# A change to a kernel

A Trainium2 kernel in Tile. Each change is traced through the code before it is run; then its result is given, and at the end why.

## The inputs

The reference program's inputs, by name, type and shape:

~~~text
L0_attn_x: float32 [8, 1024, 512]
L0_attn_norm_g: float32 [512]
L0_attn_norm_b: float32 [512]
L0_attn_Wq: float32 [512, 1024]
L0_attn_Wkv: float32 [512, 2048]
L0_attn_q_scale: float32 [64]
L0_attn_k_scale: float32 [64]
L0_attn_null_kv: float32 [16, 4, 64]
L0_attn_Wout: float32 [1024, 512]
L0_ffn_attn_mask: bool [2048, 2048]
L0_ffn_Wg: float32 [512, 16]
L0_ffn_Wq: float32 [16, 512, 64]
L0_ffn_bq: float32 [16, 64]
L0_ffn_Wkv: float32 [16, 512, 128]
L0_ffn_bkv: float32 [16, 128]
L0_ffn_Wo: float32 [16, 64, 512]
L0_ffn_bo: float32 [512]
L0_ffn_ln_g: float32 [512]
L0_ffn_ln_b: float32 [512]
~~~

## The kernel

This version passes the check below. Parts that the changes do not touch are left out, as marked.

~~~python
import collections
import math
import numpy as np
import concourse.bass as bass
import concourse.tile as tile
from concourse import mybir
from concourse._compat import with_exitstack
F32 = mybir.dt.float32
F16 = mybir.dt.float16
BF16 = mybir.dt.bfloat16
AF = mybir.ActivationFunctionType
ALU = mybir.AluOpType
AX = mybir.AxisListType
PSUM = bass.MemoryType.PSUM
DRAM = bass.MemoryType.DRAM
EPS = 1e-5
H = 16
DH = 64
N = 1024
D = 512
# ... lines 21 to 27 stand in the diff
SN = 32.0
# ... lines 29 to 35 stand in the diff
FLAG = 6.0
FPER = 2.0
LPREV = 1.0
NLAST = 5
LDUE = 13.0
LPER = 0.3
NLEAD = 4.0
RDUE = 6.0
NWAIT = 4
SMB = 4
# ... lines 46 to 58 stand in the diff
def _slopes():
    start = 2.0 ** (-2.0 ** (-(math.log2(H) - 3)))
    return np.array([start * start**i for i in range(H)], dtype=np.float32)
def shape_constants():
    tok = np.arange(N)
    kaug = np.zeros((64, N), np.float32)
    qaug = np.zeros((H, 17, N), np.float32)
    s = _slopes() * np.float32(256.0)
    hi = s.astype(np.float16).astype(np.float32)
    lo = s - hi
    for r in range(NQB):
        for half in range(2):
            row = 47 + 2 * r + half
            kaug[row] = (tok - 128 * r) / 16.0
            qaug[:, row - 47] = np.where(tok[None, :] // 128 == r, (lo if half else hi)[:, None], 0.0)
    kaug[63] = SK
    nbias = (hi + lo)[None, :, None] * ((np.array([-2, -1])[None] - 128 * np.arange(NQB)[:, None]) / 16.0)[:, None]
# ... lines 76 to 111 left out
class Event:
    def __init__(self):
        self.t, self.waiting = None, []
# ... lines 115 to 120 left out
        self.waiting = collections.deque()
    def give(self, tile, t):
        self.given[id(tile)] = t
        while self.taken and id(self.taken[0]) in self.given:
            self.free.append(self.given.pop(id(self.taken.popleft())))
        while self.waiting and self.free:
            task = self.waiting.popleft()
            self.m.resume(task, self.take(task))
    def take(self, task):
        task.floor = max(task.floor, self.free.popleft())
# ... lines 131 to 139 left out
    waiting = ()
    def __init__(self, banks, name, cap):
        self.banks, self.name, self.cap, self.held = banks, name, cap, 0
# ... lines 143 to 151 left out
        task.floor = max(task.floor, got[0])
# ... lines 153 to 156 left out
    def give(self, tile, t):
        self.held -= 1
        self.banks.idle.append((t, self.banks.index.pop(id(tile))))
class Task:
    def __init__(self, gen, due, now, last, seq):
        self.gen, self.due, self.now, self.last, self.seq = gen, due, now, last, seq
        self.floor = 0.0
    def at(self):
        return max(self.floor, self.now + LATENCY[self.last])
class Machine:
# ... lines 167 to 170 left out
        self.cur = None
    def spawn(self, gen, due=None):
        c = self.cur
        self.seq += 1
        self.alive += 1
        task = Task(gen, c.due if due is None else due, c.now if c else 0.0, c.last if c else None, self.seq)
        self.resume(task, None)
        self.cur = c
        return task
    def at(self):
        return self.cur.at()
    def set(self, ev, t=None):
        c = self.cur
        ev.t = c.at() if t is None else t
        for task in ev.waiting:
            task.floor = max(task.floor, ev.t)
            self.resume(task, None)
        self.cur = c
    def give(self, ring, tile):
        c = self.cur
        ring.give(tile, c.at())
        self.cur = c
    def resume(self, task, value):
        self.cur = task
        while True:
# ... lines 196 to 201 left out
            if isinstance(want, Event):
                if want.t is None:
                    want.waiting.append(task)
                    return
                task.floor = max(task.floor, want.t)
            elif isinstance(want, Ring):
                if want.waiting or not want.free:
                    want.waiting.append(task)
# ... lines 210 to 236 left out
    def run(self):
        while self.alive:
            best = None
            for e in ENGINES:
                f, pick = self.free[e], None
                for o in self.asked[e]:
                    start = max(f, o.want[2])
                    ring = o.want[3]
                    if ring:
                        if ring.waiting or not ring.free:
# ... lines 247 to 250 left out
                    key = (start, o.due, o.seq)
# ... lines 252 to 256 left out
            engine, cost, _, ring = task.want
            for o in engine.split("|"):
                self.asked[o].remove(task)
            if isinstance(cost, tuple) and e != "sp":
                cost = cost[engine.split("|").index(e)]
# ... lines 262 to 268 left out
            value = ring.take(task) if ring else e
            task.last, task.floor = e, 0.0
            self.resume(task, value)
@with_exitstack
def attention_block(ctx, tc, x, norm_g, norm_b, Wq, Wkv, q_scale, k_scale, null_kv, Wout, ln_g, ln_b,
                    kaug, nbias, qaug, pick, out):
    nc = InOrder(tc, ["tensor", "scalar", "vector", "gpsimd", "sync"])
    B = x.shape[0]
    NT, NS = B * NQB, B * H
    const = ctx.enter_context(tc.tile_pool(name="const", bufs=1))
    sb = ctx.enter_context(tc.tile_pool(name="sb", bufs=1))
    sm = ctx.enter_context(tc.tile_pool(name="sm", bufs=SMB))
    dr = ctx.enter_context(tc.tile_pool(name="dr", bufs=1, space=DRAM))
    ps = ctx.enter_context(tc.tile_pool(name="ps", bufs=2, space=PSUM))
    m = Machine()
    def fl(ap):
        return ap.rearrange("p a b -> p (a b)")
    def pe(n):
        return max(27.0, n / 2.4) + 3.0
    def act(n, psum=False):
        return n * 0.833 + (52.0 if psum else 93.0)
    def dve(n):
        return n / 0.96 + 69.0
    def pool(n):
        return n * 2.1 + 148.0
    def either(n):
        return dve(n), pool(n)
    def aside(n, T=NBANK, ns=None):
# ... lines 297 to 305 stand in the diff
    banks = Banks(lambda name, i: ps.tile([128, 512], F32, name=name, tag=f"bank{i}", bufs=1), 6)
# ... lines 307 to 316 stand in the diff
        "bs": ring("bs", [128, D], F32),
        "ph": ring("ph", [128, 512], F16), "pl": ring("pl", [128, 512], F16), "pf": ring("pf", [128, 512], F32),
        "qc": ring("qc", [128, N], F16, bufs=NBUF), "ka": ring("ka", [128, N], F16, bufs=NBUF),
        "sns": ring("sns", [128, NQB, H, 2], F32, bufs=3), "m0": ring("m0", [128, NQB, H], F32, bufs=3),
        "vs": ring("vs", [128, NQB, 65], F16),
        "vt": ring("vt", [128, NQB, 258], F16),
        "tT": ring("tT", [128, 128], F16, sm, bufs=4),
    }
    nc.scalar.preload_act_table_set("natural_log_exp_and_others")
    def rows(ap, width, name):
        t = const.tile([128, width], F32, name=name)
        nc.sync.dma_start(t, ap.unsqueeze(0).to_broadcast([128, width]))
        return t
    dmask = const.tile([128, 128], BF16, name="dmask")
# ... lines 331 to 351 stand in the diff
        kss = rows(k_scale, DH, "kss")
        t = m.at()
        yield "sp", copy(1 << 18), 0.0
# ... lines 355 to 370 stand in the diff
        nc.scalar.activation(y, v, AF.Ln)
        yield "act", act(width)
        nc.scalar.activation(y, y, AF.Exp, scale=-0.5)
        t = sm.tile([128, width], F32, name=tag + "t", tag=tag + "t")
        yield "pool", pool(width)
        nc.gpsimd.tensor_tensor(t, y, y, ALU.mult)
        yield "pool", pool(width)
        nc.gpsimd.tensor_tensor(t, t, v, ALU.mult)
        yield "pool", pool(width)
        nc.gpsimd.tensor_scalar(t, t, -0.5 * gain, 1.5 * gain, ALU.mult, ALU.add)
        yield "pool", pool(width)
        nc.gpsimd.tensor_tensor(y, y, t, ALU.mult)
        return y
    def on_engine(e):
        return nc.vector if e == "dve" else nc.gpsimd
    def weight(rows_, cols, name):
        return tuple(const.tile([128, rows_ // 128, cols], F16, name=name + x) for x in "hl")
    wk, wv, wq = weight(D, 1024, "wk"), weight(D, 1024, "wv"), weight(D, 1024, "wq")
    wo = weight(1024, D, "wo")
    split = {}
    WDUE = {"k0": -50.0, "v0": -48.0, "k1": -46.0, "v1": -44.0, "q0": -42.0, "q1": -40.0, "o": -10.0}
    def weights():
        turns = 0
# ... lines 394 to 400 stand in the diff
                turns += 1
                st = yield stage
                yield "sp", copy(1 << 18), 0.0
                nc.sync.dma_start(st, src[c * 128 : (c + 1) * 128, c0 : c0 + 512])
                m.spawn(split_chunk(key, w, c, o, st, stage, st))
    def weights_q():
        for c in range(4):
            stage = R[("ot", "of", "ot")[c % 3]]
            tile_ = yield stage
            st = tile_.rearrange("p a b -> p (a b)" if c % 3 != 1 else "p q s e d -> p (q s e d)").bitcast(F32)
            yield "sp", copy(1 << 19), QLOAD
            nc.sync.dma_start(st, Wq[c * 128 : (c + 1) * 128])
# ... lines 413 to 438 stand in the diff
        small = copy(1 << 13)
        nk = sb.tile([32, DH], F32, name="nk")
        for e in range(2):
            yield "sp", small, 0.0
            nc.sync.dma_start(nk[16 * e : 16 * e + 16],
                              null_kv.rearrange("(j e) (n s) d -> s e j n d", e=2, s=2)[0, e])
        nsq = sb.tile([32, DH], F32, name="nsq")
        yield "dve", dve(64)
        nc.vector.tensor_mul(nsq, nk, nk)
        nss = sm.tile([128, 1], F32, name="nss", tag="nss", bufs=1)
        nc.vector.memset(nss, 1.0)
        yield "dve", dve(64)
        nc.vector.tensor_reduce(nss[:32], nsq, AX.X, ALU.add)
        yield "dve", dve(1)
        nc.vector.tensor_scalar_max(nss, nss, 1e-24)
        nrn = yield from rsqrt(nss, 1, 0.125 * SG, "n")
        yield consts_ready
        yield "dve", dve(64)
        nc.vector.scalar_tensor_tensor(nk, nk, nrn[:32, 0:1], qks[:32], ALU.mult, ALU.mult)
        nkf = sb.tile([32, 2, DH], F16, name="nkf")
# ... lines 459 to 461 left out
        nc.vector.tensor_tensor(nkf[:, 1], nk, nkf[:, 0], ALU.subtract)
        nkt = sb.tile([128, 2 * H], F16, name="nkt")
        yield "sp", turn(32)
        nc.sync.dma_start_transpose(nkt.unsqueeze(1), fl(nkf))
        t = m.at()
        nkb = sb.tile([128, 2, 2, NPAIR, 2], F16, name="nkb")
        nc.vector.memset(nkb, 0.0)
        for e in range(2):
            for i in range(2):
# ... lines 471 to 494 stand in the diff
            nc.scalar.activation(wn[:, c, 0], p[:, : 2 * H], AF.Copy, scale=SN / (SW * SG))
            yield "dve", dve(32)
            nc.vector.scalar_tensor_tensor(wn[:, c, 1], p[:, : 2 * H], SN / (SW * SG), wn[:, c, 0], ALU.mult,
                                           ALU.subtract)
            m.give(ring_, p)
        yield "sp", copy(1 << 17), 0.0
        nc.sync.dma_start(fl(nb), nbias.unsqueeze(0).to_broadcast([128, NQB * 2 * H]))
        m.set(null_keys)
    nkv = null_kv.rearrange("h (n s) d -> s (h n) d", s=2)
    def nulls():
        small = copy(1 << 13)
# ... lines 506 to 508 left out
        nvf = sb.tile([32, 2, 65], F16, name="nvf")
        yield "act", act(64)
        nc.scalar.activation(nvf[:, 0, 0:64], nv, AF.Copy, scale=SV)
        yield "dve", dve(64)
        nc.vector.scalar_tensor_tensor(nvf[:, 1, 0:64], nv, SV, nvf[:, 0, 0:64], ALU.mult, ALU.subtract)
        nc.vector.memset(nvf[:, 0, 64:65], 1.0)
        nc.vector.memset(nvf[:, 1, 64:65], 0.0)
        nvd = dr.tile([32, 2, 65], F16, name="nvd")
# ... lines 517 to 519 left out
        nvz = dr.tile([2, 4, NQB, 2, NPAIR, 65], F16, name="nvz")
        spare = yield R["ot"]
        zero = fl(spare)[:16, : NPAIR * 65]
        yield "dve", 300
        nc.vector.memset(zero, 0.0)
        t = m.at()
        for e in range(2):
            for part, s in ((0, 0), (1, 0), (2, 1)):
                for i in range(2):
                    yield "sp", (650, 50), t
                    nc.sync.dma_start(nvz[e, part, :, i], nvs[e, s, i].unsqueeze(0).to_broadcast([NQB, NPAIR, 65]))
            yield "sp", (650, 50), t
            nc.sync.dma_start(nvz[e, 3].rearrange("q n p d -> (q n) (p d)"), zero)
        nvr = fl(spare)[:, 1024 : 1024 + NPAIR * 65].rearrange("p (a d) -> p a d", d=65)
        yield "sp", copy(1 << 17)
        nc.sync.dma_start(nvr, nvz.rearrange("e s q n p d -> (e s q n) p d"))
        pickt = const.tile([128, NQB], F16, name="pickt")
        yield "sp", small
        nc.sync.dma_start(pickt, pick)
        t = m.at()
        for pr in range(NPAIR):
            vs = yield R["vs"]
            yield "pool", 1020, t
            nc.gpsimd.tensor_tensor(vs, nvr[:, pr].unsqueeze(1).to_broadcast([128, NQB, 65]),
                                    pickt.unsqueeze(2).to_broadcast([128, NQB, 65]), ALU.mult)
            yield "sp", (475, 370)
            nc.sync.dma_start(vsel[pr], vs)
            m.give(R["vs"], vs)
        m.give(R["ot"], spare)
        m.set(null_values)
    qscr = [dr.tile([N, H * 128], F16, name=f"qscr{b}") for b in range(B)]
    kscr = [dr.tile([N, H * 128], F16, name=f"kscr{b}") for b in range(B)]
    vscr = [dr.tile([N, H * 129], F16, name=f"vscr{b}") for b in range(B)]
    oscr = [dr.tile([N, NPAIR * 256], F16, name=f"oscr{b}") for b in range(B)]
    base = [dr.tile([N, D], F32, name=f"base{b}") for b in range(B)]
    sent = collections.Counter()
    kq_sent, v_sent = [Event() for _ in range(B)], [Event() for _ in range(B)]
    o_sent = {(b, p): Event() for b in range(B) for p in range(NPAIR)}
    base_sent = {}
    def stored(what, b, ev, count):
        sent[what, b] += 1
        if sent[what, b] == count:
# ... lines 562 to 643 stand in the diff
            on_engine(e).tensor_tensor(z, z, y, op)
        m.give(R["xt"], xt)
        yield "sp", copy(1 << 18)
        nc.sync.dma_start(base[b][rs], z)
        m.give(R["z"], z)
        base_sent[T] = Event()
        m.set(base_sent[T])
    def normed(p, floor, gain, tag, keep=None):
        ss = sm.tile([128, 8], F32, name=tag + "ss", tag=tag + "ss")
        sq = yield R["sq"]
        yield "act", act(512, True)
        nc.scalar.activation(fl(sq), p, AF.Square)
        yield "dve", dve(512)
        nc.vector.tensor_reduce(ss, sq, AX.X, ALU.add)
        m.give(R["sq"], sq)
        yield "pool", pool(8)
        nc.gpsimd.tensor_scalar(ss, ss, floor, 3.0e38, ALU.max, ALU.min)
        rn = yield from rsqrt(ss, 8, gain, tag)
        if keep is not None:
            keep.append(rn)
            m.set(keep[0])
        qn = yield R["qn"]
        yield "dve", dve(512)
        nc.vector.tensor_tensor(qn, p.rearrange("p (h d) -> p h d", d=DH), rn.unsqueeze(2).to_broadcast([128, 8, DH]),
                                ALU.mult)
        m.give(bank_of.pop(id(p)), p)
        return qn
    def low_half(T, out_, v, hi):
        e = yield aside(512, T, 1113.0)
        on_engine(e).tensor_tensor(out_, v, hi, ALU.subtract)
    q_norm = {(T, half): [Event()] for T in range(NT) for half in range(2)}
    sn_sent = [Event() for _ in range(B)]
    sn_taken = [Event() for _ in range(B)]
    sns = {}
    def evac_null(T, p):
        b, tt = divmod(T, NQB)
        if tt == 0:
            sns[b] = (yield R["sns"]), (yield R["m0"])
            m.set(sn_taken[b])
# ... lines 683 to 686 left out
        nc.scalar.activation(fl(sn[:, tt]), p[:, : 2 * H], AF.Copy, scale=8.0 * SK * SW / SN)
        yield "dve", dve(32)
        nc.vector.scalar_tensor_tensor(fl(sn[:, tt]), p[:, 2 * H : 4 * H], 8.0 * SK * SW / SN, fl(sn[:, tt]),
                                       ALU.mult, ALU.add)
        m.give(bank_of.pop(id(p)), p)
        for half in range(2):
            yield q_norm[T, half][0]
            heads = slice(8 * half, 8 * half + 8)
            e = yield aside(16, T)
            on_engine(e).tensor_tensor(sn[:, tt, heads], sn[:, tt, heads],
                                       q_norm[T, half][1].unsqueeze(2).to_broadcast([128, 8, 2]), ALU.mult)
        e = yield aside(32, T)
        on_engine(e).tensor_tensor(fl(sn[:, tt]), fl(sn[:, tt]), nb[:, tt], ALU.add)
        yield "dve", dve(32)
# ... lines 701 to 712 stand in the diff
        m.give(R["kqv"], buf)
# ... lines 714 to 720 stand in the diff
        buf = yield R["kqv"]
        qo = buf[:, 0:1024].rearrange("p (h d) -> p h d", d=128)
        yield "act", act(512)
        nc.scalar.copy(qo[:, :, 64:128], qn)
        yield from low_half(T, qo[:, :, 0:64], qn, qo[:, :, 64:128])
        m.give(R["qn"], qn)
        yield "sp", copy(1 << 18)
        nc.sync.dma_start(qscr[b][rs, half * 1024 : half * 1024 + 1024], buf[:, 0:1024])
        m.give(R["kqv"], buf)
        stored("kq", b, kq_sent[b], 4 * NQB)
# ... lines 731 to 744 stand in the diff
        m.give(R["kqv"], buf)
        stored("v", b, v_sent[b], 2 * NQB)
    groups = [("k", wk, 0, evac_k), ("v", wv, 0, evac_v), ("k", wk, 1, evac_k), ("v", wv, 1, evac_v),
              ("q", wq, 0, evac_q), ("q", wq, 1, evac_q)]
    mixed = [groups[i] for i in (0, 1, 4, 2, 3, 5)]
    bank_of = {}
    def bank(T):
        if T >= NBANK:
            return R["pj"]
        return R["any"]
    def projections():
        for T in range(NT):
            b, tt = divmod(T, NQB)
            rs = slice(tt * 128, (tt + 1) * 128)
# ... lines 759 to 766 stand in the diff
                    if c == 0:
                        ring_ = bank(T)
                        p = yield "pe", pe(512), None, ring_
                        bank_of[id(p)] = ring_
                    else:
                        yield "pe", pe(512)
                    nc.tensor.matmul(p, hi, w[0][:, c, cols], start=(c == 0), stop=False)
# ... lines 774 to 783 stand in the diff
        for T in range(NT):
# ... lines 785 to 791 stand in the diff
            for c in range(4):
# ... lines 793 to 801 stand in the diff
    qgs = [sb.tile([128, N], F16, name=f"qg{i}") for i in range(NBUF)]
    rts = [sb.tile([128, 128], F16, name=f"rt{i}") for i in range(2)]
    tfs = [sb.tile([128, 8, 2 * NQB], F16, name=f"tf{i}") for i in range(4)]
    states, vts = {}, {}
    loaded, guarded = [Event() for _ in range(NS)], [Event() for _ in range(NS)]
    scored = [Event() for _ in range(NS)]
    v_loaded = [Event() for _ in range(NS // 2)]
    def first_fill():
        for i in range(NBUF):
            yield "sp", (650, 364), 0.0
            nc.sync.dma_start(kbs[i][64:128], kaug)
        for i in range(NBUF):
# ... lines 814 to 818 left out
        for t in tfs:
            nc.gpsimd.memset(fl(t), 0.0)
        m.set(filled)
    filled = Event()
    def load_head(n):
        b, h = divmod(n, H)
        cols = slice(h * 128, h * 128 + 128)
        yield filled
        yield kq_sent[b]
        if n >= NBUF:
            yield scored[n - NBUF]
        qc = yield R["qc"]
        t = m.at()
        yield "sp", turn(1024)
        nc.sync.dma_start_transpose(qc.unsqueeze(1), qscr[b][:, cols])
        tq = m.at()
        ka = yield R["ka"]
        yield "sp", turn(1024), t
        nc.sync.dma_start_transpose(ka.unsqueeze(1), kscr[b][:, cols])
        tk = m.at()
        qg, kb = qgs[n % NBUF], kbs[n % NBUF]
# ... lines 840 to 842 left out
        nc.sync.dma_start(qg[0:64], qc[64:128])
        yield "sp", (650, 364), tk
        nc.sync.dma_start(kb[0:64], ka[0:64])
        states[n] = (ka, kb, qc, qg)
        m.set(loaded[n])
    def load_values(i):
# ... lines 849 to 859 stand in the diff
    tTs = {}
    def guards():
        for n in range(NS):
            m.cur.due = n - GLEAD
            yield loaded[n]
            b, h = divmod(n, H)
            ka, kb, qc, qg = states[n]
            yield sn_sent[b]
            sn, m0 = sns[b]
            m1 = sm.tile([128, NQB], F32, name="m1", tag="m1", bufs=4)
            mx = sm.tile([128, NQB], F32, name="mx", tag="mx", bufs=4)
            left, done = [NQB + 4], Event()
            for qb in range(NQB):
                m.cur.due = n - GLEAD + qb / NQB
                q = slice(qb * 128, (qb + 1) * 128)
                prev, after = m0[:, qb, h : h + 1], None
                end = 128 * (qb + 1)
                for c0 in range(0, end, 512):
                    w = min(512, end - c0)
                    g = yield "pe", pe(w), None, R["g"]
                    nc.tensor.matmul(g[:, :w], qg[:, q], kb[:, c0 : c0 + w], start=True, stop=True)
                    if c0 + w < end:
                        later = Event()
# ... lines 883 to 889 stand in the diff
        t = m.at()
        if after:
            yield after
            t = max(t, after.t)
        yield "dve", w / 0.96 + 138.0, t
        junk = sb.tile([128, 512], BF16, name="junk", tag="junk", bufs=2)
        nc.vector.tensor_tensor_reduce(junk[:, :w], g[:, :w], gmask[:, mo : mo + w], 1.0, prev,
                                       ALU.add, ALU.max, acc)
        m.give(R["g"], g)
        if later:
            m.set(later)
        reduced(left, done)
    def reduced(left, done):
        left[0] -= 1
        if not left[0]:
            m.set(done)
    def shift(n, sn, mx, done):
        e = n % 2
        qg = states[n][3]
        yield done
        rt = rts[n % 2]
        yield "act", act(8)
        nc.scalar.activation(rt[:, 0:NQB], mx, AF.Copy, bias=LOGSP, scale=-1.0 / SK)
        m.spawn(shift_row(qg, rt, n))
        rs = sm.tile([128, NQB], F32, name="rs", tag="rs", bufs=2)
        yield "pool", pool(8)
        nc.gpsimd.tensor_scalar(rs, rt[:, 0:NQB], SK, 0.0, ALU.mult, ALU.add)
        tn = sm.tile([128, NQB, 2], F32, name="tn", tag="tn", bufs=2)
        yield "pool", pool(16)
        nc.gpsimd.tensor_tensor(tn, rs.unsqueeze(2).to_broadcast([128, NQB, 2]), sn, ALU.add)
        if n % H == H - 1:
            for ring_, t in zip(("sns", "m0"), sns.pop(n // H)):
                m.give(R[ring_], t)
        tf, tv = tfs[n % 4], fl(tn)
        yield "act", act(32)
        nc.scalar.activation(tf[:, 4 * e + 1 : 4 * e + 3], tv.unsqueeze(1).to_broadcast([128, 2, 2 * NQB]), AF.Exp,
                             scale=1.0 / SK)
        yield "act", act(16)
        nc.scalar.activation(tv, tv, AF.Exp, scale=1.0 / SK)
# ... lines 929 to 947 left out
    def scores():
        yield null_values
        for n in range(NS):
# ... lines 951 to 955 left out
            ka, kb, qc, qg = states.pop(n)
            vt, vs = vts[n // 2]
            tT = tTs.pop(n)
            for s in range(2):
# ... lines 960 to 968 left out
                for kk in range(4 * s + 4):
# ... lines 970 to 977 left out
                    sc = yield "pe", pe(w), None, R["sc"]
# ... lines 979 to 992 left out
    def weights_of(sc, w, diag, item):
# ... lines 994 to 997 left out
        ph = yield R["ph"]
        pl = yield R["pl"]
# ... lines 1000 to 1004 left out
        if m.backlog("pool", now) + w * 1.885 + 148 < m.backlog("dve", now) + dve(w) + PBIAS:
            pf = yield R["pf"]
# ... lines 1007 to 1019 left out
    def values():
        for _ in range(12 * NS):
            while not pend:
                yield more[0]
            ev, o, of, n, s, kk, _, _, vt = item = pend[0]
            m.cur.due = n + (kk / 12.0 if s == 0 else (4 + kk) / 12.0) + VDUE
            yield ev
            ph, pl = item[6:8]
# ... lines 1028 to 1042 left out
            space[0], ev = Event(), space[0]
            m.set(ev, m.cur.now)
            if last:
                m.spawn(ready(o, b, pr, e, s))
                if e == 1 and s == 1:
                    m.give(R["vt"], vt)
    ofs, of_taken = {}, collections.defaultdict(Event)
    def ready(o, b, pr, e, s):
        rd = sm.tile([128, 4], F32, name="rd", tag="rd")
        yield "dve", 90
        nc.vector.reciprocal(rd, o[:, :, 64])
        on = yield R["on"]
        yield "dve", dve(256)
        nc.vector.tensor_tensor(on, o[:, :, 0:64], rd.unsqueeze(2).to_broadcast([128, 4, DH]), ALU.mult)
        m.give(R["o"], o)
        if e == 0 and s == 0:
            ofs[b, pr] = yield R["of"]
            m.set(of_taken[b, pr])
        else:
            yield of_taken[b, pr]
        of = ofs[b, pr]
        oh = of[:, 4 * s : 4 * s + 4, 0, e]
        yield "act", act(256)
        nc.scalar.copy(oh, on)
        eng = yield aside(256, ns=631.0)
        on_engine(eng).tensor_tensor(of[:, 4 * s : 4 * s + 4, 1, e], on, oh, ALU.subtract)
        m.give(R["on"], on)
        if b == B - 1 and pr >= NLAST:
            if e == 1:
                ring_ = R[("ka", "qc")[pr % 2]]
                ot = yield ring_
                oT = ot.rearrange("p (c t) -> p c t", t=128)
                yield "sp", turn(1024)
                nc.sync.dma_start_transpose(oT, of[:, 4 * s : 4 * s + 4].rearrange("p q s e d -> p (q s e d)"))
                if s == 1:
                    m.give(R["of"], ofs.pop((b, pr)))
                turned[pr, s] = oT, ot, ring_
# ... lines 1080 to 1086 stand in the diff
    turned, o_turned = {}, {(pr, s): Event() for pr in range(NLAST, NPAIR) for s in range(2)}
# ... lines 1088 to 1094 stand in the diff
            return 16.0 * (T // NQB + 1) + FLAG + (T % NQB) * (FPER if j < -NQB else LPREV)
        return NS - 16.0 + LDUE + LPER * j
    def pairs_of(T):
        return NPAIR if T < LAST else NLAST
    def fetch(T):
        b, tt = divmod(T, NQB)
        rs = slice(tt * 128, (tt + 1) * 128)
# ... lines 1102 to 1104 left out
        yield "sp", turn(256 * np_)
        nc.sync.dma_start_transpose(ot[:, : 2 * np_], oscr[b][rs, : np_ * 256])
        ring_ = R["bs" if T < LAST else BASE_RINGS[tt]]
        bs = yield ring_
        yield "sp", copy(1 << 18), base_sent[T].t
        nc.sync.dma_start(bs, base[b][rs])
        ots[T] = ot, bs, ring_
        m.set(fetched[T])
    def add_pair(p, ring_, ot, c, pr, last):
        yield split["o", pr]
        first = p is None
        if first:
            p = yield "pe", pe(512), None, ring_
            bank_of[id(p)] = ring_
# ... lines 1119 to 1126 left out
    def outputs():
        for T in range(NT):
            m.cur.due = out_due(T)
            yield fetched[T]
            ot, bs, ring_ = ots.pop(T)
# ... lines 1132 to 1157 left out
    def finish(T, bs, ring_):
        tt = T - LAST
        half = tt // 4
# ... lines 1161 to 1171 left out
    for T in range(NT):
# ... lines 1173 to 1184 left out
    for T in range(NT):
# ... lines 1186 to 1212 left out
~~~

## The check

Each version is built for the chip and then run in the instruction-level simulator with its race detector on. The run must end, and the outputs must be finite and agree with the reference within bounds. A version can fail by a data race, a semaphore race, a deadlock, NaN or inf, wrong values, a read of memory that it has not written, or a refusal by the build. The simulator fills memory that was never written with NaN and refuses most reads of bytes that still belong to an earlier tile. Tile gives a tile its slot at its first write; tiles of one tag take their slots in the order in which the code first writes them, while other ready work may be reordered; a deadlock over slots is found when the kernel is built. The race detector takes semaphore waits and drains, with what follows from them, as order. Queue order serves between TensorE's matmuls and transposes, except in the row-tile case below; on another engine it does not order a compute instruction's write after an earlier compute instruction's read, whatever the distance. It also counts as data races, when nothing orders them, two engines on one PSUM bank and 32-partition quadrant, reads included; two matmuls from different row tiles of one tiling mode into one bank and quadrant; and two Pool instructions in which different Q7 cores both read or both write the same 16 partitions, the cores being counted from each operand's start partition. A wait on an engine's compute instruction covers its earlier compute instructions. Most reads of SBUF or PSUM bytes last written under another tensor's name are refused, padding included.

## Change 1, to the kernel above

~~~diff
--- before.py
+++ after.py
@@ -21,7 +21,6 @@
 NQB = N // 128
 NPAIR = H // 2
 SX = 256.0
-SZ = 8.0
 SW = 256.0
 SK = 16.0
 SV = 16.0
@@ -29,7 +28,7 @@
 SG = 16.0
 LOGSP = 9.0 * math.log(2.0)
 BIG = -1.0e30
-NBUF = 4
+NBUF = 5
 SKEW = 3
 GLEAD = 3.0
 PLEAD = 4.0
@@ -46,13 +45,12 @@
 NKDUE = -18.0
 POOLF = 0.5
 QLOAD = 12000.0
-NACT = 64
 EARLY = 10
 PBIAS = 0.0
 WOT = 5
 NBANK = 8
 VDUE = -0.3
-RINGS = {"pf": 3, "ph": 4, "pl": 4, "qn": 3, "kqv": 4, "nt": 2, "xt": 2, "of": 1}
+RINGS = {"pf": 3, "ph": 4, "pl": 4, "qn": 2, "kqv": 4, "nt": 3, "xt": 3, "of": 1}
 AUG0 = 111
 ENGINES = ("pe", "act", "dve", "pool", "sp")
 LATENCY = {"pe": 200.0, "act": 150.0, "dve": 130.0, "pool": 110.0, "sp": 950.0, None: 0.0}
@@ -297,9 +295,9 @@
         ns = pool(n) if ns is None else ns
         return ("dve|pool", (dve(n), ns)) if T < EARLY else ("pool", ns)
     def copy(nbytes):
-        return 475.0, nbytes / 360.0
+        return 500.0, nbytes / 300.0 + 300.0
     def turn(cols):
-        return 1240.0, cols * 0.875
+        return 1340.0, cols * 1.38
     def ring(tag, shape, dt, pool_=None, bufs=2):
         n = RINGS.get(tag, bufs)
         return Ring(m, n, lambda: (pool_ or sb).tile(shape, dt, name=tag, tag=tag, bufs=n))
@@ -307,10 +305,8 @@
     R = {
         "pj": View(banks, "pj", 3), "g": View(banks, "g", 3), "sc": View(banks, "sc", 2), "any": View(banks, "pj", 6),
         "o": ring("o", [128, 4, 65], F32, ps),
-        "xt": ring("xt", [128, D], F32), "xn": ring("xn", [128, D], F32, bufs=1),
-        "z": ring("z", [128, D], F32), "zg": ring("zg", [128, D], F32, bufs=1),
-        "natx": ring("natx", [128, 2, D], F16, bufs=1), "natz": ring("natz", [128, 2, D], F16, bufs=1), "ntx": ring("ntx", [128, 8, 128], F16),
-        "ntz": ring("ntz", [128, N], F16),
+        "xt": ring("xt", [128, D], F32, bufs=3), "z": ring("z", [128, D], F32, bufs=3),
+        "nat": ring("nat", [128, 2, D], F16), "nt": ring("nt", [128, N], F16, bufs=3),
         "qn": ring("qn", [128, 8, DH], F32), "sq": ring("sq", [128, 8, DH], F32, bufs=1),
         "kqv": ring("kqv", [128, 8 * 129], F16), "on": ring("on", [128, 4, DH], F32),
         "of": ring("of", [128, NQB, 2, 2, DH], F16), "ot": ring("ot", [128, 16, 128], F16),
@@ -331,21 +327,27 @@
     nc.gpsimd.memset(dmask, BIG)
     nc.gpsimd.affine_select(out=dmask, in_=dmask, pattern=[[-1, 128]], compare_op=ALU.is_gt, fill=0.0, base=0,
                             channel_multiplier=1)
-    gmask = const.tile([128, N], BF16, name="gmask")
-    nc.gpsimd.memset(gmask[:, : N - 128], 0.0)
-    nc.gpsimd.memset(gmask[:, N - 128 :], BIG)
-    nc.gpsimd.affine_select(out=gmask[:, N - 128 :], in_=gmask[:, N - 128 :], pattern=[[1, 128]],
+    gmask = const.tile([128, 896], BF16, name="gmask")
+    nc.gpsimd.memset(gmask[:, :768], 0.0)
+    nc.gpsimd.memset(gmask[:, 768:], BIG)
+    nc.gpsimd.affine_select(out=gmask[:, 768:], in_=gmask[:, 768:], pattern=[[1, 128]],
                             compare_op=ALU.is_gt, fill=0.0, base=0, channel_multiplier=-1)
     m.free["pool"] = 3000.0
     m.free["act"] = 2000.0
     m.free["sp"] = 600.0
     consts_ready = Event()
     def constants():
-        nonlocal gz, bz, gl, bl, qks
-        yield "sp", copy(1 << 18), 0.0
-        gz = rows(norm_g, D, "gz")
-        yield "sp", copy(1 << 18), 0.0
-        bz = rows(norm_b, D, "bz")
+        nonlocal gl, bl, qks
+        yield "sp", copy(1 << 11), 0.0
+        nc.sync.dma_start(gw, norm_g.rearrange("(c p) -> p c", p=128))
+        yield "sp", copy(1 << 11), 0.0
+        nc.sync.dma_start(bw, norm_b.rearrange("(c p) -> p c", p=128))
+        t = m.at()
+        yield "pool", 150, t
+        nc.gpsimd.tensor_scalar(gw, gw, SW, 0.0, ALU.mult, ALU.add)
+        nc.gpsimd.memset(offset_s, SX)
+        nc.gpsimd.memset(offset_m, 0.0)
+        m.set(gains_ready)
         yield "sp", copy(1 << 15), 0.0
         qks = rows(q_scale, DH, "qks")
         yield "sp", copy(1 << 15), 0.0
@@ -355,16 +357,20 @@
         gl = rows(ln_g, D, "gl")
         yield "sp", copy(1 << 18), 0.0
         bl = rows(ln_b, D, "bl")
-        yield "dve", 335, t
-        nc.vector.tensor_scalar_mul(gz, gz, SZ)
-        yield "dve", 335, t
-        nc.vector.tensor_scalar_mul(bz, bz, SZ)
+        tg = m.at()
         yield "dve", dve(64), t
         nc.vector.tensor_mul(qks, qks, kss)
         yield "dve", dve(64)
         nc.vector.tensor_scalar_mul(qks, qks, 8.0)
+        yield "dve", 335, tg
+        nc.vector.tensor_scalar_mul(gl, gl, 1.0 / SX)
         m.set(consts_ready)
-    gz = bz = gl = bl = qks = None
+    gl = bl = qks = None
+    gw = const.tile([128, D // 128], F32, name="gw")
+    bw = const.tile([128, D // 128], F32, name="bw")
+    offset_s = const.tile([128, 128], F16, name="offset_s")
+    offset_m = const.tile([128, 1024], F16, name="offset_m")
+    gains_ready, offset_ready = Event(), Event()
     def rsqrt(v, width, gain, tag):
         y = sm.tile([128, width], F32, name=tag + "y", tag=tag + "y", bufs=8 if tag[0] == "q" else SMB)
         yield "act", act(width)
@@ -394,7 +400,7 @@
         for key, w, src, c0, o in (("k0", wk, Wkv, 0, 0), ("v0", wv, Wkv, 1024, 0), ("k1", wk, Wkv, 512, 512),
                                    ("v1", wv, Wkv, 1536, 512), ("o", wo, Wout, 0, 0)):
             if key == "o":
-                yield x_ready[min(WOT, NT - 1)]
+                yield z_ready[min(WOT, NT - 1)]
             for c in range(w[0].shape[1]):
                 m.cur.due = WDUE[key]
                 stage = R[("pf", "bs", "pf", "bs", "pf")[turns % 5]]
@@ -413,26 +419,58 @@
             for half in range(2):
                 m.spawn(split_chunk(f"q{half}", wq, c, 512 * half, st[:, 512 * half : 512 * half + 512], stage, tile_),
                         WDUE[f"q{half}"])
+            yield gains_ready
+            if c == 0:
+                po = []
+                for half in range(2):
+                    po.append((yield "pe", 900.0, max(m.at(), gains_ready.t), R["any"]))
+            for half in range(2):
+                if c or half:
+                    yield "pe", 900.0
+                nc.tensor.matmul(po[half], bw[:, c : c + 1].to_broadcast([128, 128]),
+                                 st[:, 512 * half : 512 * half + 512], start=(c == 0), stop=(c == 3))
+            used_by_pe(c, stage, tile_)
+        for half in range(2):
+            cols = slice(512 * half, 512 * half + 512)
+            hi = yield R["ph"]
+            yield "act", act(512, True)
+            nc.scalar.activation(hi, po[half], AF.Copy, scale=SW)
+            yield "act", act(512)
+            nc.scalar.copy(offset_m[0:1, cols], hi[0:1])
+            yield "dve", dve(512)
+            nc.vector.scalar_tensor_tensor(offset_m[32:33, cols], po[half][32:33], SW, hi[32:33], ALU.mult,
+                                           ALU.subtract)
+            m.give(R["ph"], hi)
+            m.give(R["any"], po[half])
+        m.set(offset_ready)
+    def used_by_pe(c, stage, tile_):
+        staged[id(tile_), "q", c] += 1
+        if staged[id(tile_), "q", c] == 3:
+            m.give(stage, tile_)
     staged = collections.Counter()
     def split_chunk(key, w, c, o, st, stage, tile_):
         hi, lo = w[0][:, c, o : o + 512], w[1][:, c, o : o + 512]
+        if key[0] == "q":
+            yield gains_ready
+        gain = gw[:, c : c + 1] if key[0] == "q" else SW
         yield "act", act(512)
-        nc.scalar.activation(hi, st, AF.Copy, scale=SW)
-        e = yield "dve|pool", (dve(512), 2.0 * pool(512))
+        nc.scalar.activation(hi, st, AF.Copy, scale=gain)
+        e = yield "dve|pool", (dve(512), 2.0 * pool(512)) if key[0] != "q" else (dve(512), 1.0e9)
         if e == "dve":
-            nc.vector.scalar_tensor_tensor(lo, st, SW, hi, ALU.mult, ALU.subtract)
+            nc.vector.scalar_tensor_tensor(lo, st, gain, hi, ALU.mult, ALU.subtract)
         else:
             nc.gpsimd.tensor_scalar(st, st, SW, 0.0, ALU.mult, ALU.add)
             nc.gpsimd.tensor_tensor(lo, st, hi, ALU.subtract)
-        staged[id(tile_), key[0], c] += 1
-        if key[0] != "q" or staged[id(tile_), key[0], c] == 2:
+        if key[0] == "q":
+            used_by_pe(c, stage, tile_)
+        else:
             m.give(stage, tile_)
         m.set(split[key, c])
     for key, n in (("k0", 4), ("v0", 4), ("k1", 4), ("v1", 4), ("q0", 4), ("q1", 4), ("o", 8)):
         for c in range(n):
             split[key, c] = Event()
     vsel = [dr.tile([128, NQB, 65], F16, name=f"vsel{pr}") for pr in range(NPAIR)]
-    wn = const.tile([128, D // 128, 2, 2 * H], F16, name="wn")
+    wn = const.tile([128, D // 128 + 1, 2, 2 * H], F16, name="wn")
     nb = const.tile([128, NQB, 2 * H], F32, name="nb")
     null_keys, null_values = Event(), Event()
     def null_weights():
@@ -471,24 +509,28 @@
                 yield "sp", small, t
                 nc.sync.dma_start(fl(nkb[64 * e : 64 * e + 64, i, e]), nkt[64 * i : 64 * i + 64, 16 * e : 16 * e + 16])
         t = m.at()
-        for c in range(4):
+        for c in range(5):
             turned_ = []
-            for i in range(2):
-                for half in range(2):
-                    yield split[f"q{half}", c]
+            for src in ((wq[0][:, c], wq[1][:, c]) if c < 4 else (offset_m,)):
+                if c < 4:
+                    for half in range(2):
+                        yield split[f"q{half}", c]
+                else:
+                    yield offset_ready
                 wt = yield R["ka"]
                 yield "sp", turn(1024)
-                nc.sync.dma_start_transpose(wt.rearrange("p (j r) -> p j r", r=128), wq[i][:, c])
+                nc.sync.dma_start_transpose(wt.rearrange("p (j r) -> p j r", r=128), src)
                 turned_.append(wt)
                 t = max(t, m.at())
-            hi, lo = (wt.rearrange("p (j r) -> p j r", r=128) for wt in turned_)
+            ws = [wt.rearrange("p (j r) -> p j r", r=128) for wt in turned_]
             ring_ = bank(0)
             p = yield "pe", 24 * pe(4), t, ring_
             for j in range(NPAIR):
                 o = p[:, 4 * j : 4 * j + 4]
-                nc.tensor.matmul(o, hi[:, j], nkb[:, 0, :, j], start=True, stop=False)
-                nc.tensor.matmul(o, hi[:, j], nkb[:, 1, :, j], start=False, stop=False)
-                nc.tensor.matmul(o, lo[:, j], nkb[:, 0, :, j], start=False, stop=True)
+                nc.tensor.matmul(o, ws[0][:, j], nkb[:, 0, :, j], start=True, stop=False)
+                nc.tensor.matmul(o, ws[0][:, j], nkb[:, 1, :, j], start=False, stop=c == 4)
+                if c < 4:
+                    nc.tensor.matmul(o, ws[1][:, j], nkb[:, 0, :, j], start=False, stop=True)
             for wt in turned_:
                 m.give(R["ka"], wt)
             yield "act", act(32, True)
@@ -562,82 +604,54 @@
             m.set(ev)
     def proj_due(T):
         return -16.0 - PLEAD + 2.0 * T
-    x_ready, z_ready = [Event() for _ in range(NT)], [Event() for _ in range(NT)]
-    nts, ntzs = {}, {}
-    def norm_stats(v, tag, eps):
-        st = sm.tile([128, nc.vector.BN_STATS_DIM], F32, name=tag + "st", tag=tag + "st")
-        yield "dve", dve(512)
-        nc.vector.bn_stats(st, v)
-        mv = sm.tile([128, nc.vector.BN_AGGR_DIM], F32, name=tag + "mv", tag=tag + "mv")
-        yield "dve", 75
-        nc.vector.bn_aggr(mv, st)
-        ve = sm.tile([128, 1], F32, name=tag + "ve", tag=tag + "ve")
-        yield "dve", 69
-        nc.vector.tensor_scalar_add(ve, mv[:, 1:2], eps)
-        return mv, ve
-    def standardize(T, y, v, mv, r):
-        if 0 < T < NACT:
-            nm = sm.tile([128, 1], F32, name="nm", tag="nm")
-            yield "pool", pool(1)
-            nc.gpsimd.tensor_scalar(nm, mv[:, 0:1], r[:, 0:1], -1.0, ALU.mult, ALU.mult)
-            yield "act", 707.0
-            nc.scalar.activation(y, v, AF.Identity, bias=nm, scale=r)
-        else:
-            yield "dve", 456
-            nc.vector.tensor_scalar(y, v, mv[:, 0:1], r[:, 0:1], ALU.subtract, ALU.mult)
+    z_ready = [Event() for _ in range(NT)]
+    nts = {}
+    scl = const.tile([128, NT, 2], F32, name="scl")
+    scales = [scl[:, T] for T in range(NT)]
     def normalize(T):
         b, tt = divmod(T, NQB)
         rs = slice(tt * 128, (tt + 1) * 128)
         xt = yield R["xt"]
         yield "sp", copy(1 << 18)
         nc.sync.dma_start(xt, x[b, rs])
-        mv1, ve = yield from norm_stats(xt, "l1", EPS)
-        r1 = yield from rsqrt(ve, 1, SX, "l1")
-        xn = yield R["xn"]
-        yield from standardize(T, xn, xt, mv1, r1)
-        m.spawn(halves(T, xn))
-        mv2, ve = yield from norm_stats(xn, "l2", EPS * SX * SX)
-        r2 = yield from rsqrt(ve, 1, 1.0, "l2")
+        st = sm.tile([128, nc.vector.BN_STATS_DIM], F32, name="st", tag="st")
+        yield "dve", dve(512)
+        nc.vector.bn_stats(st, xt)
+        mv = sm.tile([128, nc.vector.BN_AGGR_DIM], F32, name="mv", tag="mv")
+        yield "dve", 75
+        nc.vector.bn_aggr(mv, st)
+        ve = sm.tile([128, 4], F32, name="ve", tag="ve")
+        cv, ck = SV / (SX * SX * SX * SW), (1e-12 * SW) ** 2
+        yield "pool", 4 * pool(1)
+        for i, (f, o) in enumerate(((1.0, EPS), (1.0 + EPS, EPS * EPS), ((1.0 + EPS) * cv, EPS * EPS * cv),
+                                    (ck, EPS * ck))):
+            nc.gpsimd.tensor_scalar(ve[:, i : i + 1], mv[:, 1:2], f, o, ALU.mult, ALU.add)
+        r = yield from rsqrt(ve[:, 0:2], 2, SX, "l")
+        nm = sm.tile([128, 1], F32, name="nm", tag="nm")
+        yield "pool", pool(1)
+        nc.gpsimd.tensor_scalar(nm, mv[:, 0:1], r[:, 1:2], -1.0, ALU.mult, ALU.mult)
+        z = yield R["z"]
+        yield "act", 707.0
+        nc.scalar.activation(z, xt, AF.Identity, bias=nm, scale=r[:, 1:2])
+        sc = scales[T]
+        yield "pool", 2 * pool(1)
+        nc.gpsimd.tensor_scalar(sc[:, 0:1], ve[:, 2:3], r[:, 0:1], r[:, 1:2], ALU.mult, ALU.mult)
+        nc.gpsimd.tensor_scalar(sc[:, 1:2], ve[:, 3:4], r[:, 1:2], r[:, 1:2], ALU.mult, ALU.mult)
+        nat = yield R["nat"]
+        yield "act", act(512)
+        nc.scalar.copy(nat[:, 0], z)
+        e = yield aside(512, T)
+        on_engine(e).tensor_tensor(nat[:, 1], z, nat[:, 0], ALU.subtract)
+        ring_z = R["qc" if T < NWAIT else "nt"]
+        buf = yield ring_z
+        nt = buf.rearrange("p (c t) -> p c t", t=128)
+        yield "sp", turn(1024)
+        nc.sync.dma_start_transpose(nt, fl(nat))
+        m.give(R["nat"], nat)
+        nts[T] = nt, buf, ring_z
+        m.set(z_ready[T])
         yield consts_ready
-        z = yield R["z"]
-        yield from standardize(T, z, xn, mv2, r2)
-        yield split_x[T]
-        m.give(R["xn"], xn)
-        zg = yield R["zg"]
-        e = yield aside(512, T)
-        on_engine(e).tensor_tensor(zg, z, gz, ALU.mult)
-        z_t = m.at()
-        e = yield aside(512, T)
-        on_engine(e).tensor_tensor(zg, zg, bz, ALU.add)
         m.spawn(residual(T, z, xt, b, rs), m.cur.due + RDUE)
-        nat = yield R["natz"]
-        yield "act", act(512)
-        nc.scalar.copy(nat[:, 0], zg)
-        e = yield aside(512, T)
-        on_engine(e).tensor_tensor(nat[:, 1], zg, nat[:, 0], ALU.subtract)
-        m.give(R["zg"], zg)
-        ring_z = R["qc" if T < NWAIT else "ntz"]
-        buf = yield ring_z
-        ntz = buf.rearrange("p (c t) -> p c t", t=128)
-        yield "sp", turn(1024)
-        nc.sync.dma_start_transpose(ntz, fl(nat))
-        m.give(R["natz"], nat)
-        ntzs[T] = ntz, buf, ring_z
-        m.set(z_ready[T])
-    split_x = [Event() for _ in range(NT)]
-    def halves(T, xn):
-        nat = yield R["natx"]
-        yield "act", act(512)
-        nc.scalar.copy(nat[:, 0], xn)
-        e = yield aside(512, T)
-        on_engine(e).tensor_tensor(nat[:, 1], xn, nat[:, 0], ALU.subtract)
-        m.set(split_x[T])
-        ntx = yield R["ntx"]
-        yield "sp", turn(1024)
-        nc.sync.dma_start_transpose(ntx, fl(nat))
-        m.give(R["natx"], nat)
-        nts[T] = ntx
-        m.set(x_ready[T])
     def residual(T, z, xt, b, rs):
         for y, op in ((gl, ALU.mult), (bl, ALU.add), (xt, ALU.add)):
             e = yield aside(512, T)
@@ -701,12 +715,13 @@
         nc.vector.tensor_reduce(m0[:, tt], sn[:, tt], AX.X, ALU.max)
         stored("n", b, sn_sent[b], NQB)
     def evac_k(p, b, rs, half):
-        qn = yield from normed(p, (1e-12 * SX * SW) ** 2, SK, "k")
+        T = b * NQB + rs.start // 128
+        qn = yield from normed(p, scales[T][:, 1:2], SK, "k")
         buf = yield R["kqv"]
         ko = buf[:, 0:1024].rearrange("p (h d) -> p h d", d=128)
         yield "act", act(512)
         nc.scalar.copy(ko[:, :, 0:64], qn)
-        yield from low_half(b * NQB + rs.start // 128, ko[:, :, 64:128], qn, ko[:, :, 0:64])
+        yield from low_half(T, ko[:, :, 64:128], qn, ko[:, :, 0:64])
         m.give(R["qn"], qn)
         yield "sp", copy(1 << 18)
         nc.sync.dma_start(kscr[b][rs, half * 1024 : half * 1024 + 1024], buf[:, 0:1024])
@@ -714,7 +729,7 @@
         stored("kq", b, kq_sent[b], 4 * NQB)
     def evac_q(p, b, rs, half):
         T = b * NQB + rs.start // 128
-        qn = yield from normed(p, (1e-12 * SZ * SW) ** 2, 1.0, f"q{half}", q_norm[T, half])
+        qn = yield from normed(p, (1e-12 * SX * SW) ** 2, 1.0, f"q{half}", q_norm[T, half])
         yield consts_ready
         e = yield aside(512, T, 1000.0)
         on_engine(e).tensor_tensor(qn, qn, qks.unsqueeze(1).to_broadcast([128, 8, DH]), ALU.mult)
@@ -731,14 +746,15 @@
     def evac_v(p, b, rs, half):
         buf = yield R["kqv"]
         vo = buf.rearrange("p (h d) -> p h d", d=129)
+        vs = scales[b * NQB + rs.start // 128][:, 0:1]
         pv = p.rearrange("p (h d) -> p h d", d=DH)
         t = m.at()
         yield "pool", 42
         nc.gpsimd.memset(vo[:, :, 128:129], 1.0)
-        yield "act", act(512, True), t
-        nc.scalar.activation(vo[:, :, 64:128], pv, AF.Copy, scale=SV / (SX * SW))
+        yield "act", act(512, True) + 93.0, t
+        nc.scalar.activation(vo[:, :, 64:128], pv, AF.Copy, scale=vs)
         yield "dve", dve(512)
-        nc.vector.scalar_tensor_tensor(vo[:, :, 0:64], pv, SV / (SX * SW), vo[:, :, 64:128], ALU.mult, ALU.subtract)
+        nc.vector.scalar_tensor_tensor(vo[:, :, 0:64], pv, vs, vo[:, :, 64:128], ALU.mult, ALU.subtract)
         m.give(bank_of.pop(id(p)), p)
         yield "sp", copy(1 << 18)
         nc.sync.dma_start(vscr[b][rs, half * 8 * 129 : (half + 1) * 8 * 129], buf)
@@ -759,8 +775,10 @@
             for i, (name, w, half, evac) in enumerate(mixed if T else groups):
                 m.cur.due = proj_due(T) + i / 3.0
                 cols = slice(half * 512, half * 512 + 512)
-                yield (z_ready if name == "q" else x_ready)[T]
-                nt = ntzs[T][0] if name == "q" else nts[T]
+                yield z_ready[T]
+                nt = nts[T][0]
+                if name == "q":
+                    yield offset_ready
                 for c in range(4):
                     yield split[name + str(half), c]
                     hi, lo = nt[:, c], nt[:, 4 + c]
@@ -774,10 +792,11 @@
                     yield "pe", pe(512)
                     nc.tensor.matmul(p, hi, w[1][:, c, cols], start=False, stop=False)
                     yield "pe", pe(512)
-                    nc.tensor.matmul(p, lo, w[0][:, c, cols], start=False, stop=(c == 3))
+                    nc.tensor.matmul(p, lo, w[0][:, c, cols], start=False, stop=(c == 3 and name != "q"))
+                if name == "q":
+                    yield "pe", pe(512)
+                    nc.tensor.matmul(p, offset_s, offset_m[:, cols], start=False, stop=True)
                 m.spawn(evac(p, b, rs, half))
-                if i == (4 if T else 3):
-                    m.give(R["ntx"], nts.pop(T))
             m.set(projected[T])
     projected = [Event() for _ in range(NT)]
     def null_scores():
@@ -785,7 +804,7 @@
             m.cur.due = proj_due(T) + (2.0 if T else 4.0)
             yield null_keys
             yield projected[T]
-            nt, buf, ring_z = ntzs.pop(T)
+            nt, buf, ring_z = nts.pop(T)
             ring_ = bank(T)
             p = yield "pe", 8 * pe(64), None, ring_
             bank_of[id(p)] = ring_
@@ -793,9 +812,10 @@
                 hi, lo = nt[:, c], nt[:, 4 + c]
                 if c == 3:
                     nc.tensor.matmul(p[:, : 2 * H], lo, wn[:, c, 0], start=False, stop=False)
-                nc.tensor.matmul(p[:, : 4 * H], hi, fl(wn[:, c]), start=(c == 0), stop=(c == 3))
+                nc.tensor.matmul(p[:, : 4 * H], hi, fl(wn[:, c]), start=(c == 0), stop=False)
                 if c < 3:
                     nc.tensor.matmul(p[:, : 2 * H], lo, wn[:, c, 0], start=False, stop=False)
+            nc.tensor.matmul(p[:, : 4 * H], offset_s, fl(wn[:, 4]), start=False, stop=True)
             m.spawn(evac_null(T, p))
             m.give(ring_z, buf)
     kbs = [sb.tile([128, N], F16, name=f"kb{i}") for i in range(NBUF)]
@@ -849,11 +869,11 @@
         b, pr = divmod(i, NPAIR)
         yield v_sent[b]
         vt = yield R["vt"]
-        yield "sp", (475, 1468)
+        yield "sp", (600, 3400)
         nc.sync.dma_start(vt, vscr[b][:, pr * 258 : (pr + 1) * 258].rearrange("(k p) c -> p k c", p=128))
         yield null_values
         vs = yield R["vs"]
-        yield "sp", (475, 370), max(null_values.t, m.cur.floor)
+        yield "sp", (600, 1500), max(null_values.t, m.cur.floor)
         nc.sync.dma_start(vs, vsel[pr])
         vts[i] = vt, vs
         m.set(v_loaded[i])
@@ -883,7 +903,7 @@
                         m.spawn(masked(g, w, 0, prev, None, m1[:, qb : qb + 1], left, done, later))
                         prev, after = m1[:, qb : qb + 1], later
                     else:
-                        m.spawn(masked(g, w, N - end + c0, prev, after, mx[:, qb : qb + 1], left, done))
+                        m.spawn(masked(g, w, 896 - w, prev, after, mx[:, qb : qb + 1], left, done))
             m.spawn(shift(n, sn[:, :, h], mx, done), n - GLEAD - 3.0)
         m.set(guards_done)
     def masked(g, w, mo, prev, after, acc, left, done, later=None):
@@ -1080,7 +1100,7 @@
                 m.set(o_turned[pr, s])
         elif e == 1 and s == 1:
             dst = oscr[b][:, pr * 256 : (pr + 1) * 256]
-            yield "sp", (475, 1456)
+            yield "sp", (520, 2000)
             nc.sync.dma_start(dst.rearrange("(q p) c -> p q c", p=128), of.rearrange("p q s e d -> p q (s e d)"))
             m.give(R["of"], ofs.pop((b, pr)))
             m.set(o_sent[b, pr])
@@ -1088,7 +1108,7 @@
     fetched = [Event() for _ in range(NT)]
     ots = {}
     LAST = NT - NQB
-    BASE_RINGS = ("bs", "xt", "z", "bs", "xt", "z", "xn", "zg")
+    BASE_RINGS = ("bs", "xt", "z", "bs", "xt", "z", "xt", "z")
     def out_due(T):
         j = T - LAST
         if j < 0:
~~~

### Trace

1. Hunks in the diff's order.
- Constants: `SZ` and `NACT` go, `NBUF` becomes 5, `RINGS` sets `qn` 2, `nt` 3, `xt` 3.
- `copy`, `turn` and four later `yield "sp"` costs: model numbers only.
- Rings: `xn`, `zg`, `natx`, `natz`, `ntx`, `ntz` give way to `nat` (2) and `nt` (3); `z` gets 3.
- `gmask` is 896 wide; `masked` starts at `896 - w`.
- `constants`: new `gw`, `bw` [128, 4] F32, `offset_s` [128, 128] F16, `offset_m` [128, 1024] F16; `gl` scaled by 1/SX.
- `weights` waits on `z_ready`.
- `weights_q`: F32 matmuls into two banks `po` of `R["any"]`, evacuated to rows 0 and 32 of `offset_m`; the stage is given back after 3 uses.
- `split_chunk`: q weights scaled by the pointer `gw[:, c]`.
- `null_weights`: a fifth chunk `wn[:, 4]` from `offset_m`.
- `normalize`: one norm, `ve` [128, 4], `scl` [128, NT, 2].
- `evac_k`, `evac_q`, `evac_v`: floors and scale.
- `projections`, `null_scores`: one added matmul with `offset_s`.
- `BASE_RINGS`: `xt` and `z` three times each.

2. Are the new loads legal? `nc.sync.dma_start(gw, norm_g.rearrange("(c p) -> p c", p=128))` reads element c·128+p of a 512-vector into `gw[p, c]`. Partition 0 reads 0, 128, 256, 384; partition 127 reads 127, 255, 383, 511. The values are those that chunk c of `Wq` needs, since `st` holds rows c·128+p. The last dimension of the source has step 128 and count 4, so no two consecutive elements are adjacent. The Trainium skill, "DMA: Bandwidth & Descriptors", states that a strided last dimension lowers to one descriptor per element and that the pattern should be rearranged so the last dimension is contiguous. Here that is 512 four-byte descriptors per load, 32 per engine, far below the 65,535 limit, so the chip could run it. Every other printed copy has a contiguous last run (64 elements or more for the rearranged loads; `pick` is a whole tensor). These two are the only element-wise copies, and they pass no argument that marks the stride as intended. Whether `dma_start` rejects such a pattern the Trainium skill does not say. The suspicion stays open: this is an operand against a stated rule, met at the first `yield` of `constants`.

3. Is SBUF exceeded? Bytes per partition removed: `xn` 2048, `zg` 2048, `natx` 2048, `natz` 2048, `ntx` 4096, `ntz` 4096, `gz` and `bz` 4096, one `qn` 2048, `gmask` 256, in all 22784. Added: `xt` 2048, `z` 2048, `nat` 4096, `nt` 6144, a fifth `qc`, `ka`, `kb`, `qg` 8192, `offset_m` 2048, `offset_s` 256, `wn` 128, `gw`, `bw`, `scl` under 600, about 25500. Growth is about 2.7 KiB less a few `sm` tags. Some tiles are left out, so the total cannot be formed.

4. Are the offset matmuls legal? `bw[:, c : c + 1].to_broadcast([128, 128])` is F32 in SBUF with free step 0, `st` is F32 [128, 512], and `po[half]` is one bank, 512 F32. c = 0 has `start=True` on each of two separate banks, c = 1, 2 accumulate, c = 3 stops. Every partition of `po` then holds `norm_b @ Wq`. The banks are held across the four loads, 2 of 6, and `m.give(R["any"], po[half])` follows the last reader. A zero-step stationary operand is new; the Trainium skill does not say that it is refused.

5. Does `split_chunk` spoil `st` before the matmul reads it? The Pool branch writes `st` in place. For q the cost is `(dve(512), 1.0e9)`, but the printed key in `run` is `(start, o.due, o.seq)`, and the lines that may weigh the cost are left out. If Pool took the task, `lo` would use `SW` without the gain and values would be wrong. That is a possible fault, not shown certain. The count closes: two `split_chunk` calls and one in `weights_q` make 3 under the key `(id(tile_), "q", c)`.

6. Is `offset_m` read before written? `nc.gpsimd.memset(offset_m, 0.0)` covers all rows before `gains_ready`. ScalarE writes row 0 from `hi[0:1]`; VectorE writes row 32 with `po[half][32:33]` and `hi[32:33]`, all starting at partition 32, one PSUM input and one SBUF input. Its read of `po` depends on `hi`, so it follows ScalarE's read of the same bank. Readers wait on `offset_ready`. `offset_s` is SX everywhere, so the sum over rows gives SX·SW·(b@Wq), the scale of `z`·(`gw`·Wq), with `z` = SX·standardized.

7. Does the single norm match? With variance v, xn = (x−m)/sqrt(v+ε), and the second norm divides by sqrt(v/(v+ε)+ε). The product is 1/sqrt(v(1+ε)+ε²), which is `ve[:, 1]`. So r0 = SX/sqrt(v+ε), r1 = SX/sqrt(ve1). For v: p = SW·r1·(x−m)W, and the wanted scale is SV·r0/(SX·SW·r1). The code gives cv·ve1·r0·r1 = cv·SX²·r0/r1 = SV·r0/(SX²·SW·r1)·SX/SX; with cv = SV/(SX³·SW) this is SV·r0/(SX·SW·r1), equal. The k floor is ck·(v+ε)·r1², the old floor times (r1·sqrt(v+ε)/SX)². `gl`/SX cancels the SX in `z`, and `residual` is spawned after `consts_ready`. All agree.

8. Null scores. Before, p = SZ·SN·s and the factor `8.0 * SK * SW / SN` gave SZ·SW·SK·8·s/SZ·…; resolved plainly: result = 8·SK·SW·SZ·s·rn/… needs the q norm. `rn` = 1/(scale·SW·|q|) with scale SZ before and SX now, and p carries the same scale, so p·rn is unchanged and the literal 8.0 was never SZ. For c = 4, `wn[:, 4]` = SN·(b@Wq·key) over rows 0 and 32, times SX from `offset_s`, which matches. The added matmul covers columns 0 to 63, set by the c = 0 start. At c = 4 `ws` has one entry and the group stops on the second matmul.

9. Mask. qb = 0: w = 128, columns 768:896, the triangle. qb = 3: w = 512, 384:896. qb = 4: c0 = 0 uses 0:512, all zero; c0 = 512, w = 128, 768:896. qb = 7: last chunk 384:896. In bounds and equal to the old windows.

10. Slots and removed waits. `split_x` guarded `xn`, which is gone. `z` is read by the split before `residual` is spawned and overwrites it. `nt` buffers return in `null_scores` after `projected[T]`. T < 4 takes four `qc` slots of 5. The last batch holds 2 `bs`, 3 `xt`, 3 `z`, exactly the ring sizes. `scl[:, T]` is written before `z_ready[T]`, and its readers follow the projections. A pointer with an immediate in Pool's `tensor_scalar` appeared in the removed `nm` line, and two F32 pointers share a dtype. No cycle shows.

11. Weighing. The arithmetic, masks, written-before-read checks and slot counts close. What remains open is all at build time or after it: the element-wise loads of `gw` and `bw` (step 2), which break a stated DMA rule on every schedule and are traced first; then SBUF growth (step 3) and the zero-step F32 stationary operand (step 4), also refusals; then the possible Pool pick (step 5), a wrong value only if the build goes through. The forecast is a refusal by the build, most likely at `nc.sync.dma_start(gw, ...)`, with a pass as the next likeliest result.

Verdict before the run: the build refuses it (chance of passing: 36 in 100).

### Result

The version passed the check.

## Why change 1 passed

A near version deadlocked:

~~~text
DeadlockException: Deadlock detected!
Tile scl_911 (needed by I-913, InstTensorScalarPtr from kernel.py::92) is waiting for a slot of tag 'scl' (without tag= or offset=, a tile's tag is its name) of pool 'sm' (bufs=8); all of that tag's slots are held by scl_234, scl_313, scl_569, scl_599, scl_618, scl_740, scl_773, scl_808.
Tile pj_1074 (needed by I-1075, InstMatmult from kernel.py::92) is waiting for a slot of tag 'bank5' of pool 'ps' (bufs=1); all of that tag's slots are held by pj_932.
If the tiles on a line above must be live at the same time, raise bufs= for their tag or give some of them another tag.
  line 1228, in kernel: with tile.TileContext(nc) as tc:
~~~

From that version to this one:

~~~diff
--- before.py
+++ after.py
@@ -606,5 +606,7 @@
         return -16.0 - PLEAD + 2.0 * T
     z_ready = [Event() for _ in range(NT)]
-    nts, scales = {}, {}
+    nts = {}
+    scl = const.tile([128, NT, 2], F32, name="scl")
+    scales = [scl[:, T] for T in range(NT)]
     def normalize(T):
         b, tt = divmod(T, NQB)
@@ -632,9 +634,8 @@
         yield "act", 707.0
         nc.scalar.activation(z, xt, AF.Identity, bias=nm, scale=r[:, 1:2])
-        sc = sm.tile([128, 2], F32, name="scl", tag="scl", bufs=8)
+        sc = scales[T]
         yield "pool", 2 * pool(1)
         nc.gpsimd.tensor_scalar(sc[:, 0:1], ve[:, 2:3], r[:, 0:1], r[:, 1:2], ALU.mult, ALU.mult)
         nc.gpsimd.tensor_scalar(sc[:, 1:2], ve[:, 3:4], r[:, 1:2], r[:, 1:2], ALU.mult, ALU.mult)
-        scales[T] = sc
         nat = yield R["nat"]
         yield "act", act(512)
~~~

The easiest place to break was the lifetime of the new per-tile scales. `normalize` writes them on Pool right after `z`. Their readers come late: `evac_k` through `scales[T][:, 1:2]`, in `normed`'s Pool `tensor_scalar`, and `evac_v` through `[:, 0:1]`. `normalize` can run more than eight tiles ahead of those readers: four `qc` buffers, three `nt` and two `nat` make nine, each past the scale write.

The near version took `sm.tile([128, 2], F32, name="scl", tag="scl", bufs=8)` outside any `Ring`, so `Machine` never held a write back for a slot. The message states the rule: a tile waits while all slots of its tag are held. `scl_911`, needed by I-913, waits behind eight holders. Likely their readers stand behind I-913 in Pool's order; the message does not name them. `pj_1074` waiting for `bank5` is likely a consequence, since evacuating `pj_932` would need Pool.

The line that keeps it right is `scl = const.tile([128, NT, 2], F32, name="scl")` with `scales = [scl[:, T] for T in range(NT)]`: one tile, two columns per T, no slot reuse. Readers follow `z_ready[T]`, set after both writes.

The build accepted the strided `gw` and `bw` loads and the zero-step F32 stationary operand. Both are not run on the chip.

The trace in hindsight. Steps 2 and 11 went wrong. Step 2 called the `gw` load "an operand against a stated rule", and step 11 turned it into a refusal. The row on strided last dimensions in the Trainium skill, "DMA: Bandwidth & Descriptors", is advice on descriptor count. What that page names as enforced at build time is the issuing engine for transpose, accumulate and cast; these are plain F32 copies on `nc.sync`. Step 2's own count, 32 data descriptors per engine, and "the chip could run it" should have lowered the suspicion. Step 11 also listed steps 3 and 4 as "also refusals" with no rule or total behind them.

Step 10 checked `scl` for write before read but never asked how many scales are live at once.

Step 7's middle term "SV·r0/(SX²·SW·r1)·SX/SX" is false by a factor SX; its final value is right. Step 8's opening formula is unfinished; its conclusion holds. Step 5's Pool pick did not spoil this run. Step 1 counts four later `yield "sp"` costs; the diff changes three, two in `load_values` and one in `ready`.

To carry over. When a change adds a small per-tile value that is read stages later, count how many can be live against its `bufs` and check whether a ring paces its writer; a column per tile in one `const` tile needs no slot. The page's advice on descriptor count for a strided DMA does not by itself state a build refusal.
